# A change to a kernel

A Trainium2 kernel in raw Bass. Each change is traced through the code before it is run; then its result is given, and at the end why.

## The inputs

From the reference program:

~~~python
kernel_name = 'mk_adaln_attn_ffn_d1_seqx_r8_6647e6'
~~~

The reference program's inputs, by name, type and shape:

~~~text
x: float32 [4, 256, 128]
fside_Bx1x1024x16_0: float32 [4, 1, 128, 16]
cond_1024: float32 [4, 128]
L0_cond_W: float32 [128, 128]
L0_cond_fc_bias: float32 [128]
L0_attn_Wq: float32 [128, 1024]
L0_attn_Wkv: float32 [128, 2048]
L0_attn_Wo: float32 [1024, 128]
L0_attn_bo: float32 [128]
L0_attn_rel_emb: float32 [129, 64]
L0_cond2_W_z: float32 [128, 128]
L0_cond2_U_z: float32 [128, 128]
L0_cond2_C_z: float32 [128, 128]
L0_cond2_b_z: float32 [128]
L0_cond2_W_r: float32 [128, 128]
L0_cond2_U_r: float32 [128, 128]
L0_cond2_C_r: float32 [128, 128]
L0_cond2_b_r: float32 [128]
L0_cond2_W: float32 [128, 128]
L0_cond2_U: float32 [128, 128]
L0_cond2_C: float32 [128, 128]
L0_cond2_b: float32 [128]
L0_ffn_gate_w: float32 [8, 128]
L0_ffn_w_gate: float32 [8, 64, 128]
L0_ffn_w_up: float32 [8, 64, 128]
L0_ffn_w_down: float32 [8, 128, 64]
~~~

## The kernel

This version passes the check below.

~~~python
from contextlib import ExitStack
import concourse.bass as bass
from concourse import mybir
F32 = mybir.dt.float32
F16 = mybir.dt.float16
BF16 = mybir.dt.bfloat16
U32 = mybir.dt.uint32
ALU = mybir.AluOpType
ACT = mybir.ActivationFunctionType
B, T, D = 4, 256, 128
RANK = 16
HEADS, DH = 16, 64
PAIRS = HEADS // 2
INNER = HEADS * DH
POS = 64
RELS = 2 * POS + 1
SCALE = DH ** -0.5
EXPERTS, HID = 8, 64
LOWEST = 3.0e38
SPLIT = 4096.0
CT = 32
CHUNKS = T // CT
ROWS = CT * B
UNITS = CHUNKS * 4 * B
QUADS = UNITS // 4
EW = T + CT - 1
PITCH = EW + 1
E_RING, SKEW_RING, POS_RING, Q_RING, Z_RING = 3, 4, 12, 8, 3
LEAD = 22
PREP_LEAD = 32
PROJ_LAG = 17
WIDE = 60
FILLER = 512
TILES = B * T // 128
JOBS = (("q", 0, 0), ("q", 1, 1), ("rel", 0, 2), ("k", 0, 3), ("k", 1, 0), ("A", 0, 1), ("A", 1, 2), ("A", 2, 3), ("A", 3, 0),
        ("R", 0, 7), ("R", 1, 6), ("R", 2, 5), ("R", 3, 4), ("R", 4, 1), ("R", 5, 2),
        ("v", 0, 3), ("v", 1, 0), ("y", 0, 7), ("y", 1, 6), ("B", 0, 2), ("B", 1, 3), ("B", 2, 0), ("B", 3, 7))
def build(nc, x, side, cond, w_cond, fc_bias, wq, wkv, wo, bo, rel,
          w_z, u_z, c_z, b_z, w_r, u_r, c_r, b_r, w_c, u_c, c_c, b_c,
          gate_w, w_gate, w_up, w_down, out):
    with ExitStack() as ctx:
        def sb(name, shape, dt=F32):
            return ctx.enter_context(nc.sbuf_tensor(name, shape, dt))
        def sem(name):
            return ctx.enter_context(nc.semaphore(name))
        bank = [ctx.enter_context(nc.psum_tensor(f"bank{i}", [128, 512], F32)) for i in range(8)]
        skew = nc.dram_tensor("skew", (SKEW_RING, 128, 4, PITCH), F32, kind="Internal").ap()
        ident = sb("ident", [128, 128])
        flip = sb("flip", [128, 128])
        iota = sb("iota", [128, EXPERTS])
        zeros = sb("zeros", [128, 512], F16)
        x_nat = sb("x_nat", [128, B * T // 128, D])
        f_nat = sb("f_nat", [128, B, RANK])
        cond_nat = sb("cond_nat", [B, D])
        w_nat = sb("w_nat", [128, D])
        rel_nat = sb("rel_nat", [128, 2, DH])
        cols = sb("cols", [128, 5])
        wq_sb = sb("wq_sb", [128, INNER])
        wkv_sb = sb("wkv_sb", [128, 2 * INNER])
        wo_sb = sb("wo_sb", [128, PAIRS, D])
        wx = sb("wx", [128, 3, D])
        wu = sb("wu", [128, 3, D])
        wc = sb("wc", [128, 3, D])
        gate_nat = sb("gate_nat", [EXPERTS, D])
        ffn_nat = sb("ffn_nat", [128, 3, 512])
        xT = sb("xT", [128, B * T])
        wT = sb("wT", [128, D])
        condT = sb("condT", [128, B])
        ybias = sb("ybias", [128, B])
        fT = sb("fT", [RANK, B, 128])
        mix = sb("mix", [128, B, D])
        yT = sb("yT", [128, B * T])
        yc = sb("yc", [128, CHUNKS, B, CT])
        y_nat = sb("y_nat", [128, B * T // 128, D])
        relT = sb("relT", [128, RELS])
        wqT = sb("wqT", [128, PAIRS, D])
        wkT = sb("wkT", [128, PAIRS, D])
        wvT = sb("wvT", [128, PAIRS, D])
        qk = sb("qk", [128, HEADS, D])
        qr = sb("qr", [128, HEADS, RELS])
        vo = sb("vo", [128, HEADS, D])
        far = sb("far", [128, CHUNKS, HEADS])
        qp = sb("qp", [128, Q_RING, B, CT, 4])
        e_sb = sb("e_sb", [128, E_RING, 4, PITCH])
        pos = sb("pos", [128, POS_RING, T])
        s_sb = sb("s_sb", [128, 2, T])
        p_sb = sb("p_sb", [128, 2, T])
        pt_sb = sb("pt_sb", [128, 2, T])
        z_sb = sb("z_sb", [128, Z_RING, 4, B, CT])
        nmax = sb("nmax", [128, 8])
        rsum = sb("rsum", [128, 8])
        rinv = sb("rinv", [128, 8])
        x1T = sb("x1T", [128, T, B])
        vbias = sb("vbias", [128, 3, B])
        up32 = sb("up32", [128, D])
        parts = sb("parts", [128, 3, D], BF16)
        uw = sb("uw", [128, 3, D], BF16)
        u32 = sb("u32", [128, 2, D])
        uc = sb("uc", [128, D])
        trz = sb("trz", [128, 2, 2, B])
        st = {n: sb(n, [128, 2, WIDE if dt == F16 else B], dt) for n, dt in (
            ("hh", F32), ("q8", F32), ("b1", F16), ("b8", F32), ("b2", F16), ("z8", F32), ("g8", F32))}
        h0 = sb("h0", [128, 1, B])
        hist = sb("hist", [128, T, B])
        ffnT = sb("ffnT", [128, 3, 512])
        gateT = sb("gateT", [128, EXPERTS])
        lg = sb("lg", [128, EXPERTS])
        top = sb("top", [128, 8])
        idx = sb("idx", [128, 8], U32)
        idxf = sb("idxf", [128, 1])
        rw = sb("rw", [128, 1])
        rw2 = sb("rw2", [128, 1])
        act_pad = sb("act_pad", [128, 1])
        pad = sb("pad", [128, 4])
        mask = sb("mask", [128, EXPERTS])
        gm = sb("gm", [128, EXPERTS, HID])
        um = sb("um", [128, EXPERTS, HID])
        th = sb("th", [128, EXPERTS, HID])
        sg = sb("sg", [128, EXPERTS, HID])
        aT = sb("aT", [128, 4, 128])
        y_out = sb("y_out", [128, D])
        ld = {n: sem(f"ld_{n}") for n in ("x", "cond", "rel", "wq", "wkv", "wo", "gru", "ffn")}
        consts, zeros_ok = sem("consts"), sem("zeros_ok")
        setup_pe, setup_act, setup_dve = sem("setup_pe"), sem("setup_act"), sem("setup_dve")
        job_pe, job_act, job_dve = sem("job_pe"), sem("job_act"), sem("job_dve")
        yc_ok, far_done, far_ok = sem("yc_ok"), sem("far_done"), sem("far_ok")
        vb_done, vb_ok, u_self, u_ok = sem("vb_done"), sem("vb_ok"), sem("u_self"), sem("u_ok")
        pr_done, fill_ok = sem("pr_done"), sem("fill_ok")
        e_act, e_dve, q_act, q_dve = sem("e_act"), sem("e_dve"), sem("q_act"), sem("q_dve")
        e_stored = [sem(f"e_stored{i}") for i in range(SKEW_RING)]
        pos_in = [sem(f"pos_in{i}") for i in range(POS_RING)]
        s_done, s_ready, p_ready, rinv_ok, pn_ok = sem("s_done"), sem("s_ready"), sem("p_ready"), sem("rinv_ok"), sem("pn_ok")
        t_done, pt_ok, v_done, z_ok = sem("t_done"), sem("pt_ok"), sem("v_done"), sem("z_ok")
        pj_done, pj_all, x1_ready = sem("pj_done"), sem("pj_all"), sem("x1_ready")
        gru_init, bits_set, seed_ok = sem("gru_init"), sem("bits_set"), sem("seed_ok")
        r_pre, z_pre, c_pre = sem("r_pre"), sem("z_pre"), sem("c_pre")
        tr_ok, tz_ok, hh_ok = sem("tr_ok"), sem("tz_ok"), sem("hh_ok")
        q8_ok, z8_ok, b8_ok, b1_ok, b2_ok = sem("q8_ok"), sem("z8_ok"), sem("b8_ok"), sem("b1_ok"), sem("b2_ok")
        g8_ok, d8_ok = sem("g8_ok"), sem("d8_ok")
        w_done, w_ok = sem("w_done"), sem("w_ok")
        lg_done, g_done, u_done, at_done, y_done = sem("lg_done"), sem("g_done"), sem("u_done"), sem("at_done"), sem("y_done")
        lg_ok, top_ok, idx_ok, idxf_ok, rwt_ok, mask_ok = (sem(n) for n in ("lg_ok", "top_ok", "idx_ok", "idxf_ok", "rwt_ok", "mask_ok"))
        gm_ok, um_ok, th_ok, sg_ok, ah_ok, aT_ok, y_ok = (sem(n) for n in ("gm_ok", "um_ok", "th_ok", "sg_ok", "ah_ok", "aT_ok", "y_ok"))
        stored = sem("stored")
        block = ctx.enter_context(nc.Block())
        col = lambda v: v.rearrange("(p a) -> p a", a=1)
        yc2 = yc[:, :, :, :].rearrange("p c b t -> p c (b t)")
        qp2 = qp[:, :, :, :, :].rearrange("p q b t h -> p q b (t h)")
        qp3 = qp[:, :, :, :, :].rearrange("p q b t h -> p q (b t) h")
        z2 = z_sb[:, :, :, :, :].rearrange("p q h b t -> p q h (b t)")
        x1f = x1T[:, :, :].rearrange("p t b -> p (t b)")
        hf = hist[:, :, :].rearrange("p t b -> p (t b)")
        def job_heads(kind, a):
            if kind == "R":
                return [a % 2 + 2 * h for h in range(3 * (a // 2), min(PAIRS, 3 * (a // 2) + 3))]
            return [a % 2 + 2 * h for h in range(4 * (a // 2), 4 * (a // 2) + 4)]
        def job_move(copy, kind, a, src):
            if kind in ("q", "k", "v"):
                return copy({"q": wqT, "k": wkT, "v": wvT}[kind][:, 4 * a:4 * a + 4, :].rearrange("p u d -> p (u d)"), src[:, :])
            if kind == "rel":
                return copy(relT[:, 0:2 * POS], src[:, 0:2 * POS])
            if kind == "y":
                return copy(y_nat[:, 4 * a:4 * a + 4, :].rearrange("p u d -> p (u d)"), src[:, :])
            heads = job_heads(kind, a)
            n = RELS if kind == "R" else D
            return copy({"A": qk, "R": qr, "B": vo}[kind][:, heads[0]:heads[-1] + 1:2, :],
                        src[:, 0:n * len(heads)].rearrange("p (h d) -> p h d", d=n))
        def x_bank(duo):
            return bank[1] if duo < PREP_LEAD // 2 and duo % 2 else bank[4]
        def e_move(copy, duo):
            q, h, c0 = duo // 2, 2 * (duo % 2), duo // 8 * CT
            at, k0, k1 = max(0, c0 - CT), max(0, CT - c0), min(2 * POS, EW + CT - c0)
            return copy(e_sb[:, q % E_RING, h:h + 2, at:at + k1 - k0],
                        x_bank(duo)[:, 0:256].rearrange("p (h k) -> p h k", h=2)[:, :, k0:k1])
        def q_move(copy, duo):
            q, h = duo // 2, 2 * (duo % 2)
            return copy(qp3[:, q % Q_RING, :, h:h + 2], x_bank(duo)[:, 256:512].rearrange("p (h n) -> p n h", h=2))
        def by_act(duo):
            return duo // 2 + 1 if duo < PREP_LEAD // 2 else duo + 1 - PREP_LEAD // 4
        def by_dve(duo):
            return min((duo + 1) // 2, PREP_LEAD // 4)
        def s_bank(n):
            return bank[7] if n < LEAD and n % 2 else bank[2]
        def t_bank(n):
            return bank[0] if n < LEAD - 1 and n % 2 else bank[3]
        def z_part(n):
            return bank[6][:, 256:384] if n < LEAD - 2 else bank[3][:, 256:384]
        def pre(gate, c, k, n=B):
            at = (256 if gate == 2 else 0) + c % 2 * 128 + k * B
            return bank[0 if gate == 0 else 1][:, at:at + n]
        @block.sync
        def _(sp):
            sp.dma_start(x_nat[:, :, :], x.rearrange("b (a p) d -> p (b a) d", p=128)).then_inc(ld["x"], 16)
            sp.dma_start(f_nat[:, :, :], side.rearrange("b a p r -> p (b a) r")).then_inc(ld["cond"], 16)
            for e in range(2):
                sp.dma_start(rel_nat[:, e, :], rel[0:128, :]).then_inc(ld["rel"], 16)
                sp.dma_start(relT[e * DH:(e + 1) * DH, 2 * POS:RELS], rel[2 * POS:RELS, :].rearrange("a d -> d a")).then_inc(ld["rel"], 16)
            sp.wait_ge(ld["wkv"], 16)
            sp.dma_start(wo_sb[:, :, :], wo.rearrange("(u p) d -> p u d", p=128)).then_inc(ld["wo"], 16)
            sp.dma_start(cols[:, 1:2], col(bo)).then_inc(ld["gru"], 16)
            for k, (w_, u_, c_, b_) in enumerate(((w_r, u_r, c_r, b_r), (w_z, u_z, c_z, b_z), (w_c, u_c, c_c, b_c))):
                sp.dma_start(cols[:, k + 2:k + 3], col(b_)).then_inc(ld["gru"], 16)
                sp.dma_start(wc[:, k, :], c_).then_inc(ld["gru"], 16)
                sp.dma_start(wx[:, k, :], w_).then_inc(ld["gru"], 16)
                sp.dma_start(wu[:, k, :], u_).then_inc(ld["gru"], 16)
            def load_ffn():
                sp.dma_start(gate_nat[:, :], gate_w).then_inc(ld["ffn"], 16)
                for j, w_ in enumerate((w_gate, w_up)):
                    sp.dma_start(ffn_nat[:, j, :].rearrange("p (a d) -> p a d", a=4),
                                 w_.rearrange("e n d -> (e n) d").rearrange("(a p) d -> p a d", p=128)).then_inc(ld["ffn"], 16)
                sp.dma_start(ffn_nat[:, 2, :].rearrange("p (e n) -> p e n", e=EXPERTS),
                             w_down.rearrange("e d n -> d e n")).then_inc(ld["ffn"], 16)
            def skew_quad(q):
                sp.wait_ge(e_act, by_act(2 * q + 1))
                sp.wait_ge(e_dve, by_dve(2 * q + 1))
                sp.wait_ge(fill_ok, q + 1)
                for n in range(4 * (q - SKEW_RING), 4 * (q - SKEW_RING) + 4):
                    if n >= 0:
                        sp.wait_ge(pos_in[n % POS_RING], 16 * (n // POS_RING + 1))
                sp.dma_start(skew[q % SKEW_RING, :, :, 0:EW], e_sb[:, q % E_RING, :, 0:EW]).then_inc(e_stored[q % SKEW_RING], 16)
            def unskew_unit(n):
                q, b = n // 4, n % 4
                if b == 0:
                    sp.wait_ge(e_stored[q % SKEW_RING], 16 * (q // SKEW_RING + 1))
                if n >= POS_RING:
                    sp.wait_ge(s_ready, n - POS_RING + 1)
                src = skew[q % SKEW_RING]
                src = bass.AP(tensor=src.tensor, offset=src.offset + b * CT * 4 * PITCH + CT - 1,
                              ap=[[4 * PITCH - 1, CT], [PITCH, 4], [1, T]])
                sp.dma_start(pos[:, n % POS_RING, :], src).then_inc(pos_in[n % POS_RING], 16)
            def store(tau):
                sp.wait_ge(y_ok, tau + 1)
                sp.dma_start(out[:, tau * CT:(tau + 1) * CT, :].rearrange("b t d -> t b d"), y_out[:, :]).then_inc(stored, 16)
            for q in range(QUADS):
                skew_quad(q)
                for b in range(4):
                    unskew_unit(4 * q + b)
                if q == 4:
                    load_ffn()
                if q >= 15 and (q - 15) % 4 == 0:
                    store((q - 15) // 4)
            for tau in range(5, TILES):
                store(tau)
            sp.wait_ge(stored, 16 * TILES)
        @block.gpsimd
        def _(pool):
            pool.memset(ident[:, :], 0.0).then_inc(consts, 1)
            pool.memset(flip[:, :], 0.0).then_inc(consts, 1)
            pool.wait_ge(consts, 2)
            pool.affine_select(out=ident[:, :], in_=ident[:, :], compare_op=ALU.not_equal, fill=1.0,
                               base=0, pattern=[[-1, 128]], channel_multiplier=1).then_inc(consts, 1)
            pool.affine_select(out=flip[:, :], in_=flip[:, :], compare_op=ALU.not_equal, fill=1.0,
                               base=-127, pattern=[[1, 128]], channel_multiplier=1).then_inc(consts, 1)
            for e in range(EXPERTS):
                pool.memset(iota[:, e:e + 1], float(e))
            pool.memset(zeros[:, :], 0.0).then_inc(zeros_ok, 1)
            pool.wait_ge(setup_act, 6)
            for c in range(CHUNKS):
                pool.tensor_copy(yc[:, c, :, :], yT[:, :].rearrange("p (b t) -> p b t", b=B)[:, :, c * CT:(c + 1) * CT]).then_inc(yc_ok, 1)
            def fill(q):
                c0 = q // 4 * CT
                if q >= E_RING:
                    pool.wait_ge(e_stored[(q - E_RING) % SKEW_RING], 16 * ((q - E_RING) // SKEW_RING + 1))
                pool.wait_ge(e_act, by_act(2 * q + 1))
                pool.wait_ge(e_dve, by_dve(2 * q + 1))
                left, right = max(0, c0 - CT), max(0, T - 2 * CT - 1 - c0)
                ins = None
                if left:
                    pool.wait_ge(far_ok, 1)
                    ins = pool.tensor_copy(e_sb[:, q % E_RING, :, 0:left],
                                           far[:, q // 4, 4 * (q % 4):4 * (q % 4) + 4].unsqueeze(2).broadcast_to([128, 4, left]))
                if right:
                    ins = pool.tensor_copy(e_sb[:, q % E_RING, :, EW - right:EW],
                                           e_sb[:, q % E_RING, :, EW - right - 1:EW - right].broadcast_to([128, 4, right]))
                ins.then_inc(fill_ok, 1)
            def normalize(n):
                pool.wait_ge(rinv_ok, n + 1)
                pool.tensor_scalar(p_sb[:, n % 2, :], p_sb[:, n % 2, :], rinv[:, n % 8:n % 8 + 1], None, ALU.mult).then_inc(pn_ok, 1)
            for q in range(4):
                fill(q)
            pool.wait_ge(ld["gru"], 208)
            pool.tensor_copy(parts[:, 0, :], wu[:, 0, :]).then_inc(u_self, 1)
            pool.wait_ge(u_self, 1)
            pool.tensor_tensor(up32[:, :], wu[:, 0, :], parts[:, 0, :], ALU.subtract).then_inc(u_self, 1)
            pool.wait_ge(u_self, 2)
            pool.tensor_copy(parts[:, 1, :], up32[:, :]).then_inc(u_self, 1)
            pool.wait_ge(u_self, 3)
            pool.tensor_tensor(parts[:, 2, :], up32[:, :], parts[:, 1, :], ALU.subtract).then_inc(u_self, 1)
            for j in range(2):
                pool.tensor_scalar(u32[:, j, :], wu[:, j, :], 0.5 / SPLIT, None, ALU.mult).then_inc(u_ok, 1)
            pool.tensor_scalar(uc[:, :], wu[:, 2, :], 0.25 / SPLIT, None, ALU.mult).then_inc(u_ok, 1)
            pool.wait_ge(u_self, 4)
            pool.tensor_scalar(uw[:, :, :], parts[:, :, :], -0.25 / SPLIT, None, ALU.mult).then_inc(u_ok, 1)
            for n in range(LEAD):
                if n >= 1:
                    normalize(n - 1)
                if n < 16 and n % 4 == 3:
                    fill(4 + n // 4)
            def tile_stage(tau, k):
                if k == 18:
                    pool.wait_ge(th_ok, 2 * tau + 2)
                    pool.wait_ge(gm_ok, 2 * tau + 2)
                    pool.tensor_tensor(sg[:, :, :], th[:, :, :], gm[:, :, :], ALU.mult).then_inc(sg_ok, 1)
                    pool.wait_ge(sg_ok, 3 * tau + 1)
                    pool.tensor_tensor(sg[:, :, :], sg[:, :, :], gm[:, :, :], ALU.add).then_inc(sg_ok, 1)
                if k == 20:
                    pool.wait_ge(um_ok, 2 * tau + 2)
                    pool.wait_ge(sg_ok, 3 * tau + 2)
                    pool.wait_ge(at_done, 2 * tau)
                    pool.tensor_tensor(um[:, :, :], sg[:, :, :], um[:, :, :], ALU.mult).then_inc(ah_ok, 1)
                    pool.memset(pad[:, 3:4], 0.0).then_inc(sg_ok, 1)
            for s in range(T // 2):
                n = LEAD + s - 1
                if n < UNITS:
                    normalize(n)
                m = PREP_LEAD + s - 1
                if s and m < UNITS and m % 4 == 3:
                    fill(m // 4)
                if s >= CT // 2:
                    tile_stage(s // (CT // 2) - 1, 2 * s % CT)
            for k in range(CT):
                tile_stage(TILES - 1, k)
        @block.tensor
        def _(pe):
            def mm(o, w_, x_, start=True, stop=True):
                return pe.matmul(o, w_, x_, start=start, stop=stop, skip_group_check=True)
            def job(j):
                kind, a, at_bank = JOBS[j]
                o = bank[at_bank]
                for last in range(j):
                    if JOBS[last][2] == at_bank and last % 2 == 0:
                        pe.wait_ge(job_act, last // 2 + 1)
                    elif JOBS[last][2] == at_bank:
                        pe.wait_ge(job_dve, last // 2 + 1)
                if kind == "R" and at_bank >= 4:
                    pe.wait_ge(setup_act, 10 - at_bank)
                if kind in ("q", "k", "v"):
                    w_ = wq_sb if kind == "q" else wkv_sb
                    at = (4 * a + (PAIRS if kind == "v" else 0)) * 128
                    for i in range(4):
                        ins = pe.transpose(o[:, i * 128:(i + 1) * 128], w_[:, at + i * 128:at + (i + 1) * 128], ident[:, :])
                elif kind == "rel":
                    ins = pe.transpose(o[:, 0:128], rel_nat[:, :, :].rearrange("p a d -> p (a d)"), flip[:, :])
                elif kind == "y":
                    for i in range(4):
                        ins = pe.transpose(o[:, i * 128:(i + 1) * 128], yT[:, (4 * a + i) * 128:(4 * a + i + 1) * 128], ident[:, :])
                else:
                    for i, h in enumerate(job_heads(kind, a)):
                        half = slice(h % 2 * DH, h % 2 * DH + DH)
                        if kind == "A":
                            ins = mm(o[:, i * D:(i + 1) * D], wqT[half, h // 2, :], wkT[half, h // 2, :])
                        elif kind == "R":
                            ins = mm(o[:, i * RELS:(i + 1) * RELS], wqT[half, h // 2, :], relT[half, :])
                        else:
                            ins = mm(o[:, i * D:(i + 1) * D], wvT[half, h // 2, :], wo_sb[half, h // 2, :])
                ins.then_inc(job_pe, 1)
            pe.wait_ge(consts, 4)
            pe.wait_ge(ld["x"], 16)
            for s in range(2):
                for k in range(4):
                    ins = pe.transpose(bank[s][:, k * 128:(k + 1) * 128], x_nat[:, s * 4 + k, :], ident[:, :])
                ins.then_inc(setup_pe, 1)
            pe.wait_ge(ld["cond"], 64)
            pe.transpose(bank[2][:, 0:128], w_nat[:, :], ident[:, :])
            pe.transpose(bank[2][:, 128:128 + B], cond_nat[:, :], ident[0:B, 0:B]).then_inc(setup_pe, 1)
            for b in range(B):
                ins = pe.transpose(bank[3][0:RANK, b * 128:(b + 1) * 128], f_nat[:, b, :], ident[:, :])
            ins.then_inc(setup_pe, 1)
            pe.wait_ge(ld["wq"], 16)
            pe.wait_ge(setup_dve, 1)
            job(0)
            pe.wait_ge(setup_act, 2)
            for b in range(B):
                ins = mm(bank[5][:, b * 128:(b + 1) * 128], fT[:, b, :], fT[:, b, :])
            ins.then_inc(setup_pe, 1)
            pe.wait_ge(setup_dve, 2)
            job(1)
            pe.wait_ge(ld["rel"], 64)
            job(2)
            pe.wait_ge(setup_dve, 5)
            for b in range(B):
                mm(bank[7 - b][:, 0:T], mix[:, b, :], xT[:, b * T:(b + 1) * T]).then_inc(setup_pe, 1)
            pe.wait_ge(ld["wkv"], 16)
            job(3)
            job(4)
            pe.wait_ge(job_act, 3)
            pe.wait_ge(job_dve, 2)
            for j in range(5, 19):
                job(j)
            pe.wait_ge(job_act, 8)
            pe.wait_ge(job_dve, 7)
            def prep(m):
                c, h, duo, e = m // HEADS, m % HEADS, m // 2, m % 2
                if e == 0:
                    before = duo - 2 if duo <= PREP_LEAD // 2 else duo - 1
                    if before >= 0 and (before % 2 == 0 or before >= PREP_LEAD // 2):
                        pe.wait_ge(e_act, by_act(before))
                        pe.wait_ge(q_act, by_act(before))
                    elif before >= 0:
                        pe.wait_ge(e_dve, by_dve(before))
                        pe.wait_ge(q_dve, by_dve(before))
                    if h == 0:
                        pe.wait_ge(yc_ok, c + 1)
                o = x_bank(duo)
                mm(o[:, e * 128:(e + 1) * 128], yc2[:, c, :], qr[:, h, 0:2 * POS])
                ins = mm(o[:, 256 + e * 128:256 + (e + 1) * 128], qk[:, h, :], yc2[:, c, :])
                if e == 1:
                    ins.then_inc(pr_done, 1)
            def scores(n):
                q, b = n // 4, n % 4
                pe.wait_ge(q_act, by_act(2 * q + 1))
                pe.wait_ge(q_dve, by_dve(2 * q + 1))
                if n >= 2:
                    pe.wait_ge(s_ready, n - 1 if n <= LEAD else n)
                mm(s_bank(n)[:, 0:T], qp2[:, q % Q_RING, b, :], yT[:, b * T:(b + 1) * T]).then_inc(s_done, 1)
            def transposes(n):
                pe.wait_ge(pn_ok, n + 1)
                if n < LEAD - 1 and n >= 2:
                    pe.wait_ge(pt_ok, n - 1)
                if n >= LEAD - 1:
                    pe.wait_ge(z_ok, n)
                for r in range(2):
                    ins = pe.transpose(t_bank(n)[:, r * 128:(r + 1) * 128], p_sb[:, n % 2, r * 128:(r + 1) * 128], ident[:, :])
                ins.then_inc(t_done, 1)
            def values(n):
                b = n % 4
                pe.wait_ge(pt_ok, n + 1)
                if n >= 1:
                    pe.wait_ge(z_ok, n)
                for r in range(2):
                    ins = mm(z_part(n), y_nat[:, 2 * b + r, :], pt_sb[:, n % 2, r * 128:(r + 1) * 128], start=(r == 0), stop=(r == 1))
                ins.then_inc(v_done, 1)
            def project(m):
                q, h = m // 4, m % HEADS
                if m % 4 == 0:
                    pe.wait_ge(z_ok, m + 4)
                if h == 0 and m:
                    pe.wait_ge(x1_ready, m // HEADS)
                mm(bank[5][:, 0:128], vo[:, h, :], z2[:, q % Z_RING, m % 4, :], start=(h == 0), stop=(h == HEADS - 1)).then_inc(pj_done, 1)
            for m in range(4):
                prep(m)
            pe.wait_ge(ld["wo"], 16)
            pe.wait_ge(job_act, 9)
            pe.wait_ge(job_dve, 8)
            job(19)
            job(20)
            for m in range(4, 8):
                prep(m)
            job(21)
            job(22)
            for m in range(8, HEADS):
                prep(m)
            pe.wait_ge(yc_ok, CHUNKS)
            pe.wait_ge(job_act, 10)
            for c in range(CHUNKS):
                ins = mm(bank[6][:, c * HEADS:(c + 1) * HEADS], yc2[:, c, :], qr[:, :, 2 * POS])
            ins.then_inc(far_done, 1)
            pe.wait_ge(ld["gru"], 208)
            for k in range(3):
                ins = mm(bank[5][:, 4 * k:4 * k + 4], wc[:, k, :], condT[:, :])
            ins.then_inc(vb_done, 1)
            pe.wait_ge(job_act, 12)
            pe.wait_ge(job_dve, 11)
            pe.wait_ge(far_ok, 1)
            for n in range(LEAD):
                scores(n)
                if n < PREP_LEAD - HEADS:
                    prep(HEADS + n)
                if n >= 2:
                    values(n - 2)
                if n >= 1:
                    transposes(n - 1)
                if n == 6:
                    pe.wait_ge(vb_ok, 1)
                if n >= 6:
                    project(n - 6)
            def filler():
                mm(bank[4][:, 0:FILLER], uw[:, 0, :], zeros[:, 0:FILLER])
            def gate_input(c, gate):
                mm(pre(gate, c, 0, 128), wx[:, gate, :], x1f[:, c * 128:(c + 1) * 128], start=False)
            pe.wait_ge(zeros_ok, 1)
            pe.wait_ge(u_ok, 4)
            pe.wait_ge(pt_ok, LEAD - 2)
            pe.wait_ge(e_dve, PREP_LEAD // 4)
            pe.wait_ge(q_dve, PREP_LEAD // 4)
            for k in range(2):
                ins = mm(bank[k][:, :], uw[:, 0, :], zeros[:, :])
            ins.then_inc(bits_set, 1)
            pe.wait_ge(e_act, PREP_LEAD // 4)
            pe.wait_ge(q_act, PREP_LEAD // 4)
            for k in range(5):
                filler()
            pe.wait_ge(x1_ready, 1)
            pe.wait_ge(seed_ok, 1)
            pe.wait_ge(gru_init, 1)
            for gate in range(3):
                gate_input(0, gate)
            def weights(t):
                if t in (1, 3, 5, 7, 13, 15):
                    i = (1, 3, 5, 7, 13, 15).index(t)
                    j, half = i // 2, i % 2
                    if i == 0:
                        pe.wait_ge(ld["ffn"], 64)
                        pe.wait_ge(z_ok, LEAD - 2)
                        pe.wait_ge(s_ready, LEAD)
                    if i == 4:
                        pe.wait_ge(w_ok, 2)
                    for k in range(2 * half, 2 * half + 2):
                        ins = pe.transpose(bank[6 + j % 2][:, k * 128:(k + 1) * 128], ffn_nat[:, j, k * 128:(k + 1) * 128], ident[:, :])
                    ins.then_inc(w_done, 1)
                if t == 17:
                    pe.wait_ge(w_ok, 4)
                    pe.transpose(bank[7][:, 0:EXPERTS], gate_nat[:, :], ident[0:EXPERTS, 0:EXPERTS]).then_inc(w_done, 1)
            def tile_stage(tau, k):
                rows = slice(tau * 128, (tau + 1) * 128)
                if k == 0:
                    pe.wait_ge(w_ok, 7)
                    pe.wait_ge(d8_ok, (tau + 1) * CT + 1)
                    pe.wait_ge(y_ok, tau)
                    mm(bank[7][:, 0:EXPERTS], hf[:, rows], gateT[:, :]).then_inc(lg_done, 1)
                if 1 <= k < 5:
                    q = k - 1
                    if q == 0:
                        pe.wait_ge(aT_ok, 2 * tau)
                    ins = mm(bank[6][:, q * 128:(q + 1) * 128], hf[:, rows], ffnT[:, 0, q * 128:(q + 1) * 128])
                    if q == 3:
                        ins.then_inc(g_done, 1)
                if 5 <= k < 9:
                    q = k - 5
                    if q == 0:
                        pe.wait_ge(lg_ok, tau + 1)
                    ins = mm(bank[7][:, q * 128:(q + 1) * 128], hf[:, rows], ffnT[:, 1, q * 128:(q + 1) * 128])
                    if q == 3:
                        ins.then_inc(u_done, 1)
                if k in (21, 22):
                    half = k - 21
                    if half == 0:
                        pe.wait_ge(ah_ok, tau + 1)
                    for q in range(2 * half, 2 * half + 2):
                        ins = pe.transpose(bank[6][:, q * 128:(q + 1) * 128], um[:, 2 * q:2 * q + 2, :].rearrange("p e n -> p (e n)"), ident[:, :])
                    ins.then_inc(at_done, 1)
                if k == 23:
                    pe.wait_ge(um_ok, 2 * tau + 2)
                    mm(bank[7][:, 0:D], x1f[:, rows], ident[:, :], stop=False)
                if k in (24, 25, 27, 28):
                    q = (24, 25, 27, 28).index(k)
                    pe.wait_ge(aT_ok, 2 * tau + 1 + q // 2)
                    ins = mm(bank[7][:, 0:D], aT[:, q, :], ffnT[:, 2, q * 128:(q + 1) * 128], start=False, stop=(q == 3))
                    if q == 3:
                        ins.then_inc(y_done, 1)
            def between(t):
                s = (t - 1) // 2
                if t % 2 == 1 and LEAD + s < UNITS:
                    scores(LEAD + s)
                elif t and t % 2 == 0 and PREP_LEAD + s < UNITS:
                    prep(PREP_LEAD + s)
                elif t and (t % 2 == 0 or s >= UNITS - LEAD + 2):
                    if s == UNITS - PREP_LEAD:
                        pe.wait_ge(e_act, by_act(UNITS // 2 - 1))
                        pe.wait_ge(q_act, by_act(UNITS // 2 - 1))
                    filler()
            def beside(t):
                s = t // 2
                if t % 2 == 0 and LEAD + s - 2 < UNITS:
                    values(LEAD + s - 2)
                if t % 2 == 1:
                    if LEAD + s - 1 < UNITS:
                        transposes(LEAD + s - 1)
                    if s == 0:
                        project(PROJ_LAG - 1)
                    if PROJ_LAG + s < UNITS:
                        project(PROJ_LAG + s)
                if s >= UNITS - LEAD + 2:
                    filler()
                if t < CT:
                    weights(t)
                else:
                    tile_stage(t // CT - 1, t % CT)
            for t in range(T):
                c, k = divmod(t, CT)
                now, before = t % 2, 1 - t % 2
                d8 = hist[:, t - 1:t, :] if t else h0[:, :, :]
                pe.wait_ge(b1_ok, t + 1)
                for j in range(3):
                    mm(pre(0, c, k, WIDE), uw[:, j, :], st["b1"][:, before, :], start=False)
                pe.wait_ge(b2_ok, t + 1)
                for j in range(2):
                    mm(pre(0, c, k, WIDE), uw[:, j, :], st["b2"][:, before, :], start=False)
                if k == CT - 1 and c + 1 < CHUNKS:
                    pe.wait_ge(x1_ready, c + 2)
                    pe.wait_ge(seed_ok, c + 2)
                    gate_input(c + 1, 0)
                between(t)
                pe.wait_ge(g8_ok, t + 1)
                mm(pre(0, c, k), u32[:, 0, :], st["g8"][:, before, :], start=False).then_inc(r_pre, 1)
                if k == CT - 1 and c + 1 < CHUNKS:
                    gate_input(c + 1, 1)
                if k == 0 and c:
                    gate_input(c, 2)
                pe.wait_ge(d8_ok, t + 1)
                mm(pre(1, c, k), u32[:, 1, :], d8, start=False).then_inc(z_pre, 1)
                beside(t)
                pe.wait_ge(q8_ok, t + 1)
                pe.wait_ge(tz_ok, t + 1)
                mm(pre(2, c, k), uc[:, :], st["q8"][:, now, :], start=False).then_inc(c_pre, 1)
            for k in range(CT):
                tile_stage(TILES - 1, k)
        @block.scalar
        def _(act):
            act.dma_start(w_nat[:, :], w_cond).then_inc(ld["cond"], 16)
            act.dma_start(cond_nat[:, :], cond).then_inc(ld["cond"], 16)
            act.dma_start(cols[:, 0:1], col(fc_bias)).then_inc(ld["cond"], 16)
            act.dma_start(wq_sb[:, :], wq).then_inc(ld["wq"], 16)
            act.dma_start(wkv_sb[:, :], wkv).then_inc(ld["wkv"], 16)
            cp = lambda o, i: act.activation(o, i, ACT.Copy)
            def job(j):
                kind, a, at_bank = JOBS[j]
                act.wait_ge(job_pe, j + 1)
                job_move(cp, kind, a, bank[at_bank]).then_inc(job_act, 1)
            act.wait_ge(consts, 4)
            act.activation(act_pad[:, :], ident[:, 0:1], ACT.Gelu)
            act.wait_ge(setup_pe, 3)
            cp(wT[:, :], bank[2][:, 0:128]).then_inc(setup_act, 1)
            act.wait_ge(setup_pe, 4)
            cp(fT[:, :, :].rearrange("p b n -> p (b n)"), bank[3][0:RANK, :]).then_inc(setup_act, 1)
            job(0)
            job(2)
            act.wait_ge(setup_dve, 3)
            for b in range(B):
                act.wait_ge(setup_pe, 6 + b)
                act.activation(yT[:, b * T:(b + 1) * T], bank[7 - b][:, 0:T], ACT.Gelu,
                               bias=ybias[:, b:b + 1]).then_inc(setup_act, 1)
            for j in range(4, 20, 2):
                job(j)
            def move_e(duo):
                q = duo // 2
                act.wait_ge(pr_done, duo + 1)
                if q >= E_RING:
                    act.wait_ge(e_stored[(q - E_RING) % SKEW_RING], 16 * ((q - E_RING) // SKEW_RING + 1))
                e_move(cp, duo).then_inc(e_act, 1)
            def move_q(duo):
                q = duo // 2
                act.wait_ge(pr_done, duo + 1)
                if q >= Q_RING:
                    act.wait_ge(s_done, 4 * (q - Q_RING) + 4)
                q_move(cp, duo).then_inc(q_act, 1)
            def exps(n):
                act.wait_ge(s_ready, n + 1)
                if n >= 2:
                    act.wait_ge(t_done, n - 1)
                act.activation(p_sb[:, n % 2, :], s_sb[:, n % 2, :], ACT.Exp, bias=nmax[:, n % 8:n % 8 + 1], scale=-1.0,
                               accum_out=rsum[:, n % 8:n % 8 + 1]).then_inc(p_ready, 1)
            def move_pt(n):
                act.wait_ge(t_done, n + 1)
                act.wait_ge(v_done, n - 1)
                cp(pt_sb[:, n % 2, :], t_bank(n)[:, 0:T]).then_inc(pt_ok, 1)
            def move_z(n):
                q, b = n // 4, n % 4
                act.wait_ge(v_done, n + 1)
                if b == 0 and q >= Z_RING:
                    act.wait_ge(pj_done, 4 * (q - Z_RING) + 4)
                cp(z_sb[:, q % Z_RING, :, b, :], z_part(n).rearrange("p (t h) -> p h t", h=4)).then_inc(z_ok, 1)
            for duo in range(0, HEADS // 2, 2):
                move_e(duo)
                move_q(duo)
                if duo < 4:
                    job(20 + duo)
            act.wait_ge(far_done, 1)
            cp(far[:, :, :].rearrange("p c h -> p (c h)"), bank[6][:, 0:CHUNKS * HEADS]).then_inc(far_ok, 1)
            for n in range(LEAD):
                if n < PREP_LEAD - HEADS and n % 4 == 1:
                    move_e((HEADS + n) // 2)
                    move_q((HEADS + n) // 2)
                exps(n)
                if n >= 2:
                    move_z(n - 2)
            def tile_stage(tau, k):
                pre_ = lambda b_, half: bank[b_][:, half * 256:(half + 1) * 256]
                if k == 6:
                    act.wait_ge(top_ok, tau + 1)
                    act.activation(rw[:, :], top[:, 0:1], ACT.Tanh, scale=0.5).then_inc(rwt_ok, 1)
                if k in (14, 18):
                    half = (k - 14) // 4
                    act.wait_ge(gm_ok, 2 * tau + half + 1)
                    act.wait_ge(sg_ok, 3 * tau)
                    act.activation(th[:, 4 * half:4 * half + 4, :], gm[:, 4 * half:4 * half + 4, :], ACT.Tanh, scale=0.5).then_inc(th_ok, 1)
                if k in (22, 26):
                    half = (k - 22) // 4
                    act.wait_ge(at_done, 2 * tau + half + 1)
                    if half == 0:
                        act.wait_ge(y_done, tau)
                        act.wait_ge(at_done, 2 * tau + 2)
                    cp(aT[:, 2 * half:2 * half + 2, :].rearrange("p a n -> p (a n)"), pre_(6, half)).then_inc(aT_ok, 1)
            for t in range(T):
                (s, odd), (c, k) = divmod(t, 2), divmod(t, CT)
                if t and not odd and LEAD + s - 1 < UNITS:
                    exps(LEAD + s - 1)
                if odd:
                    if LEAD + s - 2 < UNITS:
                        move_z(LEAD + s - 2)
                    if s and s % 2 == 0 and PREP_LEAD + s - 1 < UNITS:
                        move_q((PREP_LEAD + s - 1) // 2)
                now = t % 2
                act.wait_ge(r_pre, t + 1)
                act.activation(trz[:, now, 0, :], pre(0, c, k), ACT.Tanh, scale=0.5).then_inc(tr_ok, 1)
                act.wait_ge(z_pre, t + 1)
                act.activation(trz[:, now, 1, :], pre(1, c, k), ACT.Tanh, scale=0.5).then_inc(tz_ok, 1)
                if odd and LEAD + s - 1 < UNITS:
                    move_pt(LEAD + s - 1)
                if not odd and s and s % 2 == 0 and PREP_LEAD + s - 1 < UNITS:
                    move_e((PREP_LEAD + s - 1) // 2)
                if c:
                    tile_stage(c - 1, k)
                act.wait_ge(c_pre, t + 1)
                act.activation(st["hh"][:, now, :], pre(2, c, k), ACT.Tanh).then_inc(hh_ok, 1)
            for k in range(CT):
                tile_stage(TILES - 1, k)
        @block.vector
        def _(dve):
            cp = dve.tensor_copy
            stt = dve.scalar_tensor_tensor
            def job(j):
                kind, a, at_bank = JOBS[j]
                dve.wait_ge(job_pe, j + 1)
                job_move(cp, kind, a, bank[at_bank]).then_inc(job_dve, 1)
            dve.wait_ge(setup_pe, 1)
            cp(xT[:, 0:512], bank[0][:, :]).then_inc(setup_dve, 1)
            dve.wait_ge(setup_pe, 3)
            cp(xT[:, 512:1024], bank[1][:, :])
            dve.wait_ge(setup_act, 1)
            cp(condT[:, :], bank[2][:, 128:128 + B]).then_inc(setup_dve, 1)
            dve.wait_ge(setup_dve, 2)
            dve.tensor_scalar(ybias[:, :], condT[:, :], cols[:, 0:1], None, ALU.add).then_inc(setup_dve, 1)
            dve.wait_ge(setup_pe, 5)
            for b in range(B):
                ins = stt(mix[:, b, :], bank[5][:, b * 128:(b + 1) * 128], 1.0 / (D * RANK), wT[:, :], ALU.mult, ALU.add)
            ins.then_inc(setup_dve, 2)
            job(1)
            for n, ok in (("b1", b1_ok), ("b2", b2_ok), ("g8", g8_ok)):
                dve.memset(st[n][:, :, :], 0.0).then_inc(ok, 1)
            dve.memset(h0[:, :, :], 0.0).then_inc(d8_ok, 1)
            dve.memset(pad[:, :], 0.0).then_inc(gru_init, 1)
            for j in range(3, 18, 2):
                job(j)
            def move_eq(duo):
                q = duo // 2
                dve.wait_ge(pr_done, duo + 1)
                if q >= E_RING:
                    dve.wait_ge(e_stored[(q - E_RING) % SKEW_RING], 16 * ((q - E_RING) // SKEW_RING + 1))
                e_move(cp, duo).then_inc(e_dve, 1)
                q_move(cp, duo).then_inc(q_dve, 1)
            def sums(n):
                dve.wait_ge(s_done, n + 1)
                dve.wait_ge(pos_in[n % POS_RING], 16 * (n // POS_RING + 1))
                if n >= 2:
                    dve.wait_ge(p_ready, n - 1)
                dve.memset(pad[:, n % 2:n % 2 + 1], 0.0)
                dve.tensor_tensor_reduce(out=s_sb[:, n % 2, :], in0=s_bank(n)[:, 0:T], in1=pos[:, n % POS_RING, :], scale=-SCALE,
                                         scalar=LOWEST, op0=ALU.add, op1=ALU.min, accum_out=nmax[:, n % 8:n % 8 + 1]).then_inc(s_ready, 1)
            def invert(n):
                dve.wait_ge(p_ready, n + 1)
                dve.reciprocal(rinv[:, n % 8:n % 8 + 1], rsum[:, n % 8:n % 8 + 1]).then_inc(rinv_ok, 1)
            def move_pt(n):
                dve.wait_ge(t_done, n + 1)
                if n >= 2:
                    dve.wait_ge(v_done, n - 1)
                cp(pt_sb[:, n % 2, :], t_bank(n)[:, 0:T]).then_inc(pt_ok, 1)
            def residual(c):
                dve.wait_ge(pj_done, (c + 1) * HEADS)
                dve.wait_ge(ld["gru"], 208)
                stt(x1T[:, c * CT:(c + 1) * CT, :].rearrange("p t b -> p b t"), bank[5][:, 0:128].rearrange("p (b t) -> p b t", b=B),
                    cols[:, 1:2], xT[:, :].rearrange("p (b t) -> p b t", b=B)[:, :, c * CT:(c + 1) * CT],
                    ALU.add, ALU.add).then_inc(x1_ready, 1)
            def seed_r(c):
                return cp(pre(0, c, 0, 128).rearrange("p (t b) -> p t b", b=B), vbias[:, 0:1, :].broadcast_to([128, CT, B]))
            def seed_zc(c):
                cp(pre(1, c, 0, 128).rearrange("p (t b) -> p t b", b=B), vbias[:, 1:2, :].broadcast_to([128, CT, B]))
                return cp(pre(2, c, 0, 128).rearrange("p (t b) -> p t b", b=B), vbias[:, 2:3, :].broadcast_to([128, CT, B]))
            for duo in range(1, HEADS // 2, 2):
                move_eq(duo)
                if duo < 4:
                    job(18 + duo)
            dve.wait_ge(vb_done, 1)
            dve.wait_ge(ld["gru"], 208)
            for k in range(3):
                ins = dve.tensor_scalar(vbias[:, k, :], bank[5][:, 4 * k:4 * k + 4], cols[:, 2 + k:3 + k], None, ALU.add)
            ins.then_inc(vb_ok, 1)
            for n in range(LEAD):
                if n >= 1:
                    invert(n - 1)
                if n >= 2:
                    move_pt(n - 2)
                sums(n)
                if n < PREP_LEAD - HEADS and n % 4 == 3:
                    move_eq((HEADS + n) // 2)
            dve.wait_ge(bits_set, 1)
            dve.wait_ge(vb_ok, 1)
            seed_r(0)
            seed_zc(0).then_inc(seed_ok, 1)
            residual(0)
            move_pt(LEAD - 2)
            def weights(t):
                if t in (4, 6, 8, 10, 16, 18):
                    i = (4, 6, 8, 10, 16, 18).index(t)
                    j, half = i // 2, i % 2
                    part = slice(half * 256, half * 256 + 256)
                    dve.wait_ge(w_done, i + 1 + (1 - half))
                    dve.tensor_scalar(ffnT[:, j, part], bank[6 + j % 2][:, part], 0.5 if j == 2 else 0.5 / SPLIT, None, ALU.mult).then_inc(w_ok, 1)
                if t == 20:
                    dve.wait_ge(w_done, 7)
                    dve.tensor_scalar(gateT[:, :], bank[7][:, 0:EXPERTS], 0.5 / SPLIT, None, ALU.mult).then_inc(w_ok, 1)
            def tile_stage(tau, k):
                def gated(o, b_, half, ok):
                    part = slice(4 * half, 4 * half + 4)
                    src = bank[b_][:, :].rearrange("p (e n) -> p e n", e=EXPERTS)
                    dve.tensor_tensor(o[:, part, :], src[:, part, :], mask[:, part].unsqueeze(2).broadcast_to([128, 4, HID]),
                                      ALU.mult).then_inc(ok, 1)
                if k == 2:
                    dve.wait_ge(lg_done, tau + 1)
                    cp(lg[:, :], bank[7][:, 0:EXPERTS]).then_inc(lg_ok, 1)
                if k == 4:
                    dve.wait_ge(lg_ok, tau + 1)
                    dve.memset(pad[:, 2:3], 0.0)
                    dve.max(top[:, :], lg[:, :]).then_inc(top_ok, 1)
                if k == 6:
                    dve.wait_ge(top_ok, tau + 1)
                    dve.memset(pad[:, 2:3], 0.0)
                    dve.max_index(idx[:, :], top[:, :], lg[:, :]).then_inc(idx_ok, 1)
                if k == 8:
                    dve.wait_ge(idx_ok, tau + 1)
                    cp(idxf[:, :], idx[:, 0:1])
                    dve.wait_ge(rwt_ok, tau + 1)
                    dve.tensor_scalar(rw2[:, :], rw[:, :], 0.5, 0.5, ALU.mult, ALU.add).then_inc(idxf_ok, 1)
                    dve.wait_ge(idxf_ok, tau + 1)
                    dve.tensor_scalar(mask[:, :], iota[:, :], idxf[:, :], rw2[:, :], ALU.is_equal, ALU.mult).then_inc(mask_ok, 1)
                if k in (10, 12):
                    dve.wait_ge(mask_ok, tau + 1)
                    dve.wait_ge(g_done, tau + 1)
                    dve.wait_ge(sg_ok, 3 * tau)
                    gated(gm, 6, (k - 10) // 2, gm_ok)
                if k in (14, 16):
                    dve.wait_ge(u_done, tau + 1)
                    dve.wait_ge(at_done, 2 * tau)
                    gated(um, 7, (k - 14) // 2, um_ok)
                if k == 30:
                    dve.wait_ge(y_done, tau + 1)
                    if tau:
                        dve.wait_ge(stored, 16 * tau)
                    cp(y_out[:, :], bank[7][:, 0:D]).then_inc(y_ok, 1)
            dve.wait_ge(gru_init, 1)
            for t in range(T):
                (s, odd), (c, k) = divmod(t, 2), divmod(t, CT)
                now = t % 2
                if odd:
                    if LEAD + s < UNITS:
                        sums(LEAD + s)
                else:
                    if k == CT - 2 and c + 1 < CHUNKS:
                        residual(c + 1)
                    if c:
                        tile_stage(c - 1, k)
                    else:
                        weights(t)
                d8 = hist[:, t - 1:t, :].rearrange("p a b -> p (a b)") if t else h0[:, 0, :]
                new = {n: a[:, now, 0:B] for n, a in st.items()}
                tr, tz = trz[:, now, 0, :], trz[:, now, 1, :]
                dve.wait_ge(tr_ok, t + 1)
                dve.wait_ge(d8_ok, t + 1)
                stt(new["q8"], tr, 1.0, d8, ALU.add, ALU.mult).then_inc(q8_ok, 1)
                seeds = k == CT - 4 and c + 1 < CHUNKS
                if seeds:
                    seed_r(c + 1)
                dve.wait_ge(tz_ok, t + 1)
                dve.tensor_scalar(new["z8"], tz, 1.0, SPLIT, ALU.add, ALU.mult).then_inc(z8_ok, 1)
                stt(new["b8"], tz, -1.0, d8, ALU.add, ALU.mult).then_inc(b8_ok, 1)
                stt(new["b1"], tz, -1.0, d8, ALU.add, ALU.mult).then_inc(b1_ok, 1)
                dve.wait_ge(b8_ok, t + 1)
                dve.wait_ge(b1_ok, t + 2)
                dve.tensor_tensor(new["b2"], new["b8"], new["b1"], ALU.subtract).then_inc(b2_ok, 1)
                if not odd and LEAD + s - 1 < UNITS:
                    invert(LEAD + s - 1)
                dve.wait_ge(hh_ok, t + 1)
                dve.wait_ge(z8_ok, t + 1)
                dve.tensor_tensor(new["g8"], new["z8"], new["hh"], ALU.mult).then_inc(g8_ok, 1)
                if seeds:
                    seed_zc(c + 1).then_inc(seed_ok, 1)
                dve.wait_ge(g8_ok, t + 2)
                stt(hist[:, t:t + 1, :].rearrange("p a b -> p (a b)"), new["b8"], -0.5, new["g8"], ALU.mult, ALU.add).then_inc(d8_ok, 1)
            for k in range(CT):
                tile_stage(TILES - 1, k)
_INS = ['x', 'fside_Bx1x1024x16_0', 'cond_1024', 'L0_cond_W', 'L0_cond_fc_bias', 'L0_attn_Wq', 'L0_attn_Wkv', 'L0_attn_Wo',
        'L0_attn_bo', 'L0_attn_rel_emb', 'L0_cond2_W_z', 'L0_cond2_U_z', 'L0_cond2_C_z', 'L0_cond2_b_z', 'L0_cond2_W_r',
        'L0_cond2_U_r', 'L0_cond2_C_r', 'L0_cond2_b_r', 'L0_cond2_W', 'L0_cond2_U', 'L0_cond2_C', 'L0_cond2_b',
        'L0_ffn_gate_w', 'L0_ffn_w_gate', 'L0_ffn_w_up', 'L0_ffn_w_down']
def kernel(**inputs):
    import numpy as _np
    import concourse.bacc as _bacc
    from concourse import mybir as _mybir
    from concourse.bass_utils import run_bass_kernel_spmd as _run
    nc = _bacc.Bacc("TRN2", target_bir_lowering=False, num_devices=1)
    arrays, args = {}, []
    for name in _INS:
        a = _np.ascontiguousarray(inputs[name])
        arrays[f"in_{name}"] = a
        args.append(nc.dram_tensor(f"in_{name}", a.shape, _mybir.dt.from_np(a.dtype), kind="ExternalInput").ap())
    out = nc.dram_tensor("out", (B, T, D), _mybir.dt.float32, kind="ExternalOutput").ap()
    build(nc, *args, out)
    r = _run(nc, [arrays], core_ids=[0])
    return r.results[0]["out"]
~~~

## The check

Each version is built for the chip and then run in the instruction-level simulator with its race detector on. The run must end, and the outputs must be finite and agree with the reference within bounds. A version can fail by a data race, a semaphore race, a deadlock, NaN or inf, wrong values, a read of memory that it has not written, or a refusal by the build. The simulator fills memory that was never written with NaN and refuses most reads of bytes that still belong to an earlier tile. The race detector takes semaphore waits and drains, with what follows from them, as order. Queue order serves between TensorE's matmuls and transposes, except in the row-tile case below; on another engine it does not order a compute instruction's write after an earlier compute instruction's read, whatever the distance. It also counts as data races, when nothing orders them, two engines on one PSUM bank and 32-partition quadrant, reads included; two matmuls from different row tiles of one tiling mode into one bank and quadrant; and two Pool instructions in which different Q7 cores both read or both write the same 16 partitions, the cores being counted from each operand's start partition. A wait on an engine's compute instruction covers its earlier compute instructions. Most reads of SBUF or PSUM bytes last written under another tensor's name are refused, padding included.

## Change 1, to the kernel above

~~~diff
--- before.py
+++ after.py
@@ -35,6 +35,7 @@
 JOBS = (("q", 0, 0), ("q", 1, 1), ("rel", 0, 2), ("k", 0, 3), ("k", 1, 0), ("A", 0, 1), ("A", 1, 2), ("A", 2, 3), ("A", 3, 0),
         ("R", 0, 7), ("R", 1, 6), ("R", 2, 5), ("R", 3, 4), ("R", 4, 1), ("R", 5, 2),
         ("v", 0, 3), ("v", 1, 0), ("y", 0, 7), ("y", 1, 6), ("B", 0, 2), ("B", 1, 3), ("B", 2, 0), ("B", 3, 7))
+TILE_AT = (0, 1, 2, 3, 4, 5, 6, 7, 8, 21, 22, 23, 24, 25, 27, 28)
 def build(nc, x, side, cond, w_cond, fc_bias, wq, wkv, wo, bo, rel,
           w_z, u_z, c_z, b_z, w_r, u_r, c_r, b_r, w_c, u_c, c_c, b_c,
           gate_w, w_gate, w_up, w_down, out):
@@ -552,30 +553,43 @@
                 s = (t - 1) // 2
                 if t % 2 == 1 and LEAD + s < UNITS:
                     scores(LEAD + s)
-                elif t and t % 2 == 0 and PREP_LEAD + s < UNITS:
+                elif t % 2 == 1:
+                    filler()
+                elif t and PREP_LEAD + s < UNITS:
                     prep(PREP_LEAD + s)
-                elif t and (t % 2 == 0 or s >= UNITS - LEAD + 2):
+                elif t:
                     if s == UNITS - PREP_LEAD:
                         pe.wait_ge(e_act, by_act(UNITS // 2 - 1))
                         pe.wait_ge(q_act, by_act(UNITS // 2 - 1))
                     filler()
+                    if LEAD + s - 2 < UNITS:
+                        filler()
             def beside(t):
-                s = t // 2
-                if t % 2 == 0 and LEAD + s - 2 < UNITS:
-                    values(LEAD + s - 2)
-                if t % 2 == 1:
+                s, k = t // 2, t % CT
+                spare = 0 if t < CT or k in TILE_AT else 1
+                if t % 2 == 0:
+                    if LEAD + s - 2 < UNITS:
+                        values(LEAD + s - 2)
+                    else:
+                        spare += 1
+                else:
                     if LEAD + s - 1 < UNITS:
                         transposes(LEAD + s - 1)
                     if s == 0:
                         project(PROJ_LAG - 1)
                     if PROJ_LAG + s < UNITS:
                         project(PROJ_LAG + s)
-                if s >= UNITS - LEAD + 2:
-                    filler()
+                    else:
+                        spare += 1
                 if t < CT:
                     weights(t)
                 else:
-                    tile_stage(t // CT - 1, t % CT)
+                    tile_stage(t // CT - 1, k)
+                if PROJ_LAG + s >= UNITS - 4:
+                    for _ in range(spare):
+                        filler()
+                elif t % 2 == 1:
+                    mm(bank[4][:, 0:FILLER // 2], uw[:, 0, :], zeros[:, 0:FILLER // 2])
             for t in range(T):
                 c, k = divmod(t, CT)
                 now, before = t % 2, 1 - t % 2
~~~

### Trace

1. Hunk by hunk.
 - Hunk 1 adds the tuple `TILE_AT`, sixteen step indices, used only by the tensor queue.
 - Hunk 2, `between`: for odd t beyond the scores, `filler()` runs always; for even t beyond the preps, one filler and, while `LEAD + s - 2 < UNITS`, a second one. These write `bank[4][:, 0:512]` from `uw` and `zeros`.
 - Hunk 2, `beside`: a count `spare` replaces the old filler at `s >= UNITS - LEAD + 2`. It now drives fillers from `PROJ_LAG + s >= UNITS - 4`. Otherwise, on odd t, a new `mm(bank[4][:, 0:FILLER // 2], uw[:, 0, :], zeros[:, 0:FILLER // 2])` is issued. No semaphore is added or removed.

2. Operands. `FILLER // 2` is 256, so the output is 256 fp32 columns of one bank, which is within 512. `uw[:, 0, :]` is BF16 128x128 and `zeros` is F16, as in the existing `filler()`. Both were waited for by `pe.wait_ge(u_ok, 4)` and `pe.wait_ge(zeros_ok, 1)` before the loop. `spare`, `k` and `s` are local to `beside`. Nothing there for the build to refuse.

3. Sizes for the loop. CHUNKS = 256/32 = 8, so UNITS = 8*4*4 = 128. LEAD = 22, PREP_LEAD = 32, PROJ_LAG = 17. The filler branch needs 17 + s >= 124, so s >= 107, t >= 214. The new half-width matmul therefore runs at every odd t from 1 to 213.

4. Hunk `between`, late part. An even t reaches the last branch when 32 + s >= 128, so s = (t-1)//2 = 96, t = 194. by_act(63) = 63 + 1 - 8 = 56: 8 moves by ACT before duo 16 plus 48 from it on, so all reads of bank 4 are over. The second filler follows under 22 + 96 - 2 = 116 < 128, behind the same wait. Odd fillers begin at 22 + s >= 128, s = 106, t = 213, later still. This part is ordered behind those two waits.

5. Hunk `beside`, late part. The branch with `spare` starts at t = 214, also after t = 194. A sample: t = 220, k = 28, which is in `TILE_AT`, so spare starts at 0; s = 110 gives 22 + 108 = 130, not below 128, so spare becomes 1 and one filler is issued. Bank 4 has no reader by then.

6. The half-width matmul remains. Who else uses bank 4 while it runs? `x_bank(duo)` returns `bank[4]` for every duo >= 16. The preps issued at even t >= 2 are `prep(PREP_LEAD + s)`: t = 2 gives s = 0, prep(32), duo 16, e = 0; t = 4 gives prep(33), duo 16, e = 1; t = 6 gives prep(34), duo 17. So duo 16 is being built in bank 4 from t = 2 to t = 4, and is drained by ACT after that.

7. First trip, t = 1. The matmul writes columns 0:256 before prep(32). Earlier reads of bank 4 by ACT were covered by `pe.wait_ge(e_act, PREP_LEAD // 4)` and its `q_act` twin. Harmless at this trip.

8. Trip t = 3. Is anything live in columns 0:256? prep(32) at t = 2 wrote `o[:, 0:128]` (the position logits of head 0) and `o[:, 256:384]`. The matmul at t = 3 has the default `start=True` and a zero moving operand. As the Trainium skill's page on PSUM states, a `first_mm` matmul overwrites its own output, so columns 0:128 become 0. prep(33) at t = 4 writes only 128:256 and 384:512. `e_move(cp, 16)` then copies a zero block for the first head of the pair. The value damage recurs for every duo from 16 to 63, since an odd t always lies between the two preps. Those zeros reach `skew`, `pos` and the softmax, so wrong attention weights follow in the later chunks.

9. Trip t = 5. Is the bank read by ACT when the matmul is issued? ACT's readers of duo 16: `move_e((PREP_LEAD + s - 1) // 2)` at even t with s even, t = 4, s = 2, (33)//2 = 16; `move_q` with the same index at odd t = 5, s = 2, after `move_z(22)` and before `act.wait_ge(r_pre, 6)`. `q_move` reads `bank[4][:, 256:512]`.

10. Which waits does the tensor queue pass before the matmul of t = 5? `b1_ok`, `b2_ok`, `g8_ok` and `d8_ok` at 6. The sixth `d8_ok` is the write of `hist` at step 4 (one comes from the memset of `h0`), which followed `hh_ok` 5, the ACT activation at the end of step 4. That covers `move_e(16)`, which is earlier on ACT. It does not cover `move_q(16)`, which is issued after it.

11. Other waits in t = 5. `scores(24)` waits `q_act` at by_act(13) = 7, already met. `transposes(23)` waits `pn_ok` 24 and `z_ok` 23; the 23rd `z_ok` is `move_z(22)`, just before `move_q(16)` on ACT, so it does not cover that copy. `project(19)` has 19 % 4 = 3 and h = 3, no wait. `weights(5)` has i = 2, no wait. `q8_ok` 6 and `tz_ok` 6 are waited only after `beside(t)`. The wait that would cover the copy, `q_act` at by_act(16) = 9, sits in prep(34) at t = 6, one step later.

12. Does the column split help, 0:256 against 256:512? The same PSUM page says engines must be kept apart by bank and quadrant, not by address; a TensorE write against a ScalarE read of disjoint columns collides. The output covers all 128 partitions, so all four quadrants are shared. The pair is unordered in both directions: ACT's `move_q(16)` waits only `pr_done` 17 and `s_done`, neither of which comes from the matmul of t = 5.

13. Middle trip for the pattern: t = 101, s = 50, s even: `move_q(81 // 2 = 40)` against the matmul of t = 101. Waits are of the same form, and `q_act` for duo 40 is waited at t = 102. The same exposure appears every fourth step up to prep's end.

14. Weighing. Two faults stand: zeros over the first head's logits, seen only when the outputs are compared, and an unordered TensorE write beside a ScalarE read in bank 4, first at t = 5. The second is independent of timing, because no chain of waits orders the pair, and the detector meets it during the run, before any comparison. The forecast is a data race on PSUM bank 4 between the half-width matmul and `move_q(16)`, with wrong values behind it.

Verdict before the run: it fails with a data race (chance of passing: 2 in 100).

### Result

The version failed with a data race.

~~~text
PsumBankConflict: PSUM bank conflict (core 0): PE WRITE(bank4) and the earlier Activation READ(bank4) both use PSUM bank 4, partitions 0-31, and nothing orders them: the earlier instruction is Activation instruction #107 and engine PE is only synchronized with Activation instructions through #106.
Prior Instruction I-7777 : ACT Activation wait:S[s_done]>=4 out=[dt.float32@qp_set:[[4096, 128], [4, 128], [1, 2]]] in=[dt.float32@bank4_set+256:[[512, 128], [1, 128], [128, 2]], 0, 1, 0] func=ActivationFunctionType.Copy  update:S[q_act]++1
Current Instruction I-1848 :  PE Matmult out=[dt.float32@bank4_set:[[512, 128], [1, 256]]] in=[dt.float16@zeros_set:[[512, 128], [1, 256]], dt.bfloat16@uw_set:[[384, 128], [1, 128]]] start_tensor_calc=True stop_tensor_calc=True tile_size=(128, 128) tile_position=(0, 0) 
~~~

## Trying a fix

Steps 10 to 12 found it: Activation #107, reading `bank4_set+256` after `s_done>=4`, is `move_q(16)`; I-1848 is the 256-column matmul of t = 5, synchronized only through #106. Step 8's zeroed columns need mending too: PE must own bank 4, and live columns must be spared.

~~~diff
--- before.py
+++ after.py
@@ -589,6 +589,7 @@
                     for _ in range(spare):
                         filler()
-                elif t % 2 == 1:
-                    mm(bank[4][:, 0:FILLER // 2], uw[:, 0, :], zeros[:, 0:FILLER // 2])
+                elif t % 4 >= 2:
+                    for at in (128, 384):
+                        mm(bank[4][:, at:at + FILLER // 4], uw[:, 0, :], zeros[:, 0:FILLER // 4])
             for t in range(T):
                 c, k = divmod(t, CT)
~~~

At t % 4 of 2 or 3, the even prep has waited for the previous duo's `e_act` and `q_act`, and ACT waits for the odd prep's `pr_done`. Columns 128:256 and 384:512 are then overwritten by that odd prep; the even prep's data stay. Cleared bits do no harm, since every group here is one matmul. From t = 194 the drained bank has no reader. The remaining risk is a hidden fault in the late fillers, which looks small. Chance of passing: 94 in 100.

The patched version passed the check.

The patched version passed, so the race is gone and the outputs agree; it was not run on a chip. The patch cures the fault and adds no wait. It moves the half-width fillers at t % 4 of 1 one step later, from t = 1 to t = 2 and so on, and gives up that of t = 213, since t = 214 takes the `spare` branch. Each one left, those at t % 4 of 3 included, is issued in two 128-column pieces. "the previous duo's `e_act` and `q_act`" is false for duo 16: it waits for duo 14, bank 4's previous user.

## Why change 1 failed

The rule is the PSUM page of the Trainium skill: engines are kept apart by bank and 32-partition quadrant, so a TensorE write needs an order against every ScalarE read there, at any columns. Before the change, the loop wrote bank 4 only in `prep`, whose even call waits for the bank's last drain, and in fillers behind the waits at `UNITS - PREP_LEAD`.

A chip could be harmed wherever the two overlap in time: the page measures `PSUM_COLLISION` and mostly wrong reads for TensorE writes against ScalarE reads. The zeroed columns of step 8 would come out wrong even in perfect order.

The trace in hindsight. Step 11's last sentence is inexact: `q8_ok` 6 and `tz_ok` 6, waited at the end of t = 5, already cover the copy, before `q_act` 9 at t = 6; they too come after the matmul. Steps 9, 10 and 12 hold and decided it, together with step 11's finding that no wait before the matmul covers the copy.

The result settles step 12's question about disjoint columns. It does not show step 8's fault, the zeros over columns 0:128, which no run tested alone. The patched version avoids it because its pieces touch only 128:256 and 384:512, which the odd prep writes afterwards. No step leaned on left-out lines or a guess.

To carry over. When a filler matmul is added to a PSUM bank that another engine still drains, find the wait that covers that engine's last read and check that it precedes the new write, and check that the engine's next read waits for that write or for a later TensorE matmul, transpose or drain; disjoint columns of one bank and quadrant give no protection. Check also whether the filler's `start=True` write falls on columns that an earlier matmul wrote and that have still to be read, or clears the bits of an accumulation still open in that bank and quadrant.
